# A change to a kernel

A Trainium2 kernel in raw Bass for eight cores. Each change is traced through the code before it is run; then its result is given, and at the end why.

## The inputs

From the reference program:

~~~python
kernel_name = 'mk_conv_preact_d1_conv_nhwc256_6165e3'
_drawn_inputs = setup_inputs
def setup_inputs(seed: int = 0):
    np.random.seed(seed)
    _w = jnp.asarray
    def _rec_inputs():
        import jax
        import jax.numpy as jnp
        _gk = jax.random.key(seed)
        x = 1.508e-05 + 1 * jax.random.normal(jax.random.fold_in(_gk, 1), (4, 256, 256, 256), jnp.float32)
        return x
    x = _rec_inputs()
    def _L0_conv_setup():
        import jax, jax.numpy as jnp
        import numpy as np
        DB4 = np.array([0.23037781330885523, 0.7148465705525415, 0.6308807679295904, -0.02798376941698385, -0.18703481171888114, 0.030841381835986965, 0.032883011666982945, -0.010597401784997278], dtype=np.float32)
        def _corr_valid(u, f):
            L = f.shape[0]
            B = int(np.prod(u.shape[:-1]))
            out = jax.lax.conv_general_dilated(u.reshape(B, 1, u.shape[-1]), f.reshape(1, 1, L), window_strides=(1,), padding='VALID', dimension_numbers=('NCW', 'OIW', 'NCW'))
            return out.reshape(u.shape[:-1] + (out.shape[-1],))
        def _recon_axis(s, w, h0, h1, axis):
            L = h0.shape[0]
            P = (L - 2) // 2 + 1
            x = jnp.stack([s, w])
            x = jnp.moveaxis(x, axis + 1, -1)
            N = x.shape[-1]
            x = jnp.concatenate([x[..., N - P:], x], axis=-1)[..., 1:]
            up = jnp.stack([jnp.zeros_like(x), x], axis=-1).reshape(x.shape[:-1] + (-1,))
            up = jnp.pad(up, [(0, 0)] * (up.ndim - 1) + [(0, 1)])
            y = _corr_valid(up[0], h0) + _corr_valid(up[1], h1)
            return jnp.moveaxis(y, -1, axis)
        key = jax.random.key(seed)
        x = jax.random.normal(key, (4, 256, 256, 256), dtype=jnp.float32)
        h = jnp.asarray(DB4)
        return {'x': x, 'h': h}
    _L0_conv_all = _L0_conv_setup()
    _L0_conv_in = {k: v for k, v in _L0_conv_all.items() if k in ('h', )}
    del _L0_conv_all
    return {
        "x": x,
        "L0_conv_h": _L0_conv_in["h"],
    }
def setup_inputs(seed=0):
    import zlib
    import numpy as np
    out = dict(_drawn_inputs(seed))
    spreads = {}
    factors = {}
    for name, (base, spread) in spreads.items():
        noise = np.random.default_rng([zlib.crc32(name.encode()), seed]).standard_normal(out[name].shape)
        drawn = base * np.exp(spread * noise) if base else spread * noise
        out[name] = jnp.asarray(drawn.astype(out[name].dtype))
    for name, factor in factors.items():
        out[name] = (out[name] * factor).astype(out[name].dtype)
    return out
~~~

## The kernel

This version passes the check below.

~~~python
from contextlib import ExitStack
import numpy as np
import concourse.bass as bass
from concourse import mybir
P = 128
HALF = P // 2
CORES = 8
B, H, W, C = 4, 256, 256, 256
TAPS = 8
GROUPS = 32
GC = C // GROUPS
EPS = 1e-5
REACH = TAPS // 2 - 1
CO = C // CORES
CIN = CO // 2 + REACH
CH = 2 * CIN
THIRDS = 3
SIX = 6
ONES = THIRDS * CH
KC = ONES + 1
PADS = 6
ONLY = GC - REACH
SR = 4
WP = 4
TILES = W // 2 // WP
QUARTERS = P // CO
STRIPS = H // 2 // SR // QUARTERS
POS = 4 * SR * WP
HALO = TAPS - 2
ROWS, COLS = 2 * SR, 2 * WP + HALO
OWN = 2 * WP * ROWS
N1 = COLS * ROWS
N2 = THIRDS * CO
CHUNK = W * ROWS
WIDTHS = (7, 7, 6, 6, 6)
RANGES = len(WIDTHS)
FIRST = [sum(WIDTHS[:j]) for j in range(RANGES)]
PRODUCTS = [-(-WIDTHS[j] * QUARTERS // 2 // THIRDS) for j in range(RANGES)]
PRODUCT0 = [sum(PRODUCTS[:j]) for j in range(RANGES + 1)]
PT = PRODUCT0[RANGES] * P
SHORT = [PRODUCT0[j + 1] - 1 for j in range(RANGES) if WIDTHS[j] * QUARTERS // 2 % THIRDS]
PIECE_AT = (0, 5, 10, 14, 18)
PART = {v: (2, 4) if v >= STRIPS - 2 else (2,) for v in range(STRIPS)}
UNITS = STRIPS
RING = 10
SHIFT_UNITS = UNITS // 2
SHIFT_AT = 3
SUMS_UNIT = UNITS - 2
STATS = [(0, 1), (2, 3), (4,), (5,), (6,), (7,), (), ()]
RS = 4
ALL = B * UNITS
FRONT = (RING % UNITS, RING % UNITS + 1)
FRONT_RANGES = 3
FRONT_PIECES = 3
BEHIND = ((), (), (), (0,), (1, 2, 3, 4))
BANKS_C, BANKS_HW = 3, 4
assert TILES == sum(WIDTHS) and max(WIDTHS) * OWN + N1 - OWN <= 512 and SHORT == [4, 9] and PT == 22 * P
RA, RB, RE = 5 * UNITS, UNITS, 8
NREC = RA + RB + RE
KINDS = 3
MASKS = KINDS + 1 + KINDS
GN = GC * H * W
FILL = CIN * UNITS * len(SHORT) * P
LE = (ONLY * H * W - PADS * UNITS * PT - FILL) // (P // 2)
NA, NB, NE = 256, 128, LE // RE // 2
assert 2 * (P // 2) * NE * RE == ONLY * H * W - PADS * UNITS * PT - FILL and KC + 2 * PADS < P
O_H, O_W = 0, 2 * ROWS
O_C = O_W + COLS
NCOEF = O_C + CO
F32 = mybir.dt.float32
ALU = mybir.AluOpType
ACT = mybir.ActivationFunctionType
AX = mybir.AxisListType
def tap_table():
    t = np.zeros((P, TAPS, NCOEF), np.float32)
    def put(p, col, high, d):
        if 0 <= d < TAPS:
            if high:
                t[p, TAPS - 1 - d, col] = 1.0 if d % 2 == 0 else -1.0
            else:
                t[p, d, col] = 1.0
    for p in range(P):
        strip, hh, hi, wh, wi = p // 64, p // 32 % 2, p // 8 % 4, p // 4 % 2, p % 4
        for phase in range(2):
            for n in range(ROWS):
                put(p, O_H + phase * ROWS + n, hh, n - 2 * hi + (0 if strip == phase else ROWS))
        for n in range(COLS):
            put(p, O_W + n, wh, n - 2 * wi)
        if p < ONES:
            c = p % CH
            for n in range(CO):
                put(p, O_C + n, c // CIN, n - 2 * (c % CIN - REACH))
    return t
def group_of():
    main = np.full(P, -1)
    for p in range(ONES):
        c = p % CH
        main[p] = 3 * (c // CIN) + (0 if c % CIN < REACH else 1 + (c % CIN - REACH) // GC)
    main[KC:KC + PADS], main[KC + PADS:KC + 2 * PADS] = 0, 3
    extra = np.where(np.arange(P) < P // 2, 0, 3)
    last = (THIRDS - 1) * CH
    short = np.where((np.arange(P) >= last) & (np.arange(P) < ONES), np.where(np.arange(P) - last < CIN, 0, 3), main)
    return main, short, extra
def group_masks():
    main, short, extra = group_of()
    a, b, e = ((group[:, None] == np.arange(SIX)) * (n / GN) for group, n in ((main, NA), (short, NB), (extra, NE)))
    whole = (main[:, None] == np.arange(SIX))
    part, rest = ((group[:, None] == np.arange(SIX)) for group in (short, extra))
    share = 2 * (RA // UNITS * SHIFT_UNITS * a.sum(0) + RB // UNITS * SHIFT_UNITS * b.sum(0) + RE * e.sum(0))
    return np.stack([a, b, e, whole, whole / share, part / share, rest / share], axis=1).astype(np.float32)
def third_masks():
    m = np.zeros((P, THIRDS), np.float32)
    for j in range(THIRDS):
        m[j * CH:(j + 1) * CH, j] = 1.0
    return m
def mean_matrix():
    return np.diag((np.arange(P) < ONES).astype(np.float32))
def wavelet_preact_kernel(nc, x, extra, resid_in, h, taps, gmasks, masks, ident, out):
    with ExitStack() as ctx:
        def sb(name, shape):
            return ctx.enter_context(nc.sbuf_tensor(name, shape, F32))
        def sem(name):
            return ctx.enter_context(nc.semaphore(name))
        x_ring = [sb(f"x_ring{s}", [P, PT]) for s in range(RING)]
        x_extra = sb("x_extra", [P, LE])
        resid = [sb(f"resid{s}", [P, CHUNK]) for s in range(RS)]
        z = sb("z", [P, TILES, QUARTERS * CO])
        stash = sb("stash", [P // 2, TILES, QUARTERS * CO])
        records = sb("records", [P, NREC, 6])
        taps_sb = sb("taps_sb", [P, TAPS, NCOEF])
        h_sb = sb("h_sb", [P, TAPS])
        gmask_sb = sb("gmask_sb", [P, MASKS, SIX])
        ones = sb("ones", [P, P])
        masks_sb = sb("masks_sb", [P, THIRDS])
        mean_mat = sb("mean_mat", [P, P])
        m_c = sb("m_c", [P, N2])
        m_hw = sb("m_hw", [P, 2, N1])
        mc_scaled = sb("mc_scaled", [P, N2])
        mc_full = [sb(f"mc_full{s}", [P, N2]) for s in range(2)]
        sums = sb("sums", [P, 2, KINDS])
        shares = sb("shares", [P, 2, KINDS, SIX])
        picked = sb("picked", [P, KINDS, KINDS, SIX])
        shift = sb("shift", [P, KINDS])
        dev = sb("dev", [P, 2, 2 * NREC])
        moments = sb("moments", [P, 2])
        var_neg = sb("var_neg", [P, 1])
        var_sb = sb("var_sb", [P, 1])
        std_sb = sb("std_sb", [P, 1])
        inv0 = sb("inv0", [P, 1])
        newton = sb("newton", [P, 1])
        warm = sb("warm", [P, 1])
        ps_c = [ctx.enter_context(nc.psum_tensor(f"ps_c{s}", [P, 512], F32)) for s in range(BANKS_C)]
        ps_hw = [ctx.enter_context(nc.psum_tensor(f"ps_hw{s}", [P, 512], F32)) for s in range(BANKS_HW)]
        ps_stat = ctx.enter_context(nc.psum_tensor("ps_stat", [P, 512], F32))
        consts_loaded = sem("consts_loaded")
        gmask_loaded = sem("gmask_loaded")
        mean_mat_loaded = sem("mean_mat_loaded")
        coef_ready = sem("coef_ready")
        dve_chain = sem("dve_chain")
        tap_done = sem("tap_done")
        recorded = sem("recorded")
        ones_ready = sem("ones_ready")
        x_loaded = [sem(f"x_loaded{s}") for s in range(RING)]
        part_loaded = {(v, piece): sem(f"part_loaded{v}_{piece}") for v in PART for piece in PART[v]}
        front_loaded = {u: sem(f"front_loaded{u}") for u in FRONT}
        extra_loaded = sem("extra_loaded")
        extra_used = sem("extra_used")
        resid_loaded = [sem(f"resid_loaded{s}") for s in range(RS)]
        stored = [sem(f"stored{s}") for s in range(RS)]
        last_stored = sem("last_stored")
        c_done = sem("c_done")
        stashed = sem("stashed")
        z_ready = sem("z_ready")
        z_first = sem("z_first")
        hw_done = sem("hw_done")
        added = sem("added")
        shift_shares_ready = sem("shift_shares_ready")
        shift_done = sem("shift_done")
        shares_ready = sem("shares_ready")
        moments_done = sem("moments_done")
        var_ready = sem("var_ready")
        std_ready = sem("std_ready")
        mc_scaled_ready = sem("mc_scaled_ready")
        mc_done = sem("mc_done")
        mc_ready = sem("mc_ready")
        def c_count(b, k, j):
            return (b * STRIPS + (0 if k < 2 else k)) * RANGES + (2 * j + k if k < 2 else j) + 1
        def z_count(b, k, j):
            if (b, k) == (0, 0):
                return j + 1
            return c_count(b, k, j) + (b - 1) * RANGES
        def unit_of(g):
            b, r = divmod(g, STRIPS * RANGES)
            return (b, r % 2, r // 2) if r < 2 * RANGES else (b, *divmod(r, RANGES))
        def hw_count(b, n, j):
            return (b * STRIPS + n) * RANGES + j + 1
        block = ctx.enter_context(nc.Block())
        @block.sync
        def _(sp):
            def load_x(v):
                if v >= RING:
                    sp.wait_ge(c_done, c_count(*divmod(v - RING, UNITS), RANGES - 1))
                at = PRODUCT0[FRONT_RANGES] * P if v >= RING and v % UNITS in FRONT else 0
                sp.dma_start(x_ring[v % RING][:, at:], x[v // UNITS, v % UNITS, :, at:]).then_inc(x_loaded[v % RING], 16)
            def load_front(v):
                sp.wait_ge(c_done, c_count(*divmod(v - RING, UNITS), FRONT_RANGES - 1))
                at = PRODUCT0[FRONT_RANGES] * P
                sp.dma_start(x_ring[v % RING][:, 0:at], x[v // UNITS, v % UNITS, :, 0:at]
                             ).then_inc(front_loaded[v % UNITS], 16)
            def load_extra(b):
                if b >= 1:
                    sp.wait_ge(extra_used, b)
                sp.dma_start(x_extra[:, :], extra[b]).then_inc(extra_loaded, 16)
            def load_resid(v):
                s = v % RS
                if v >= RS:
                    sp.wait_ge(stored[s], 16 * (v // RS))
                sp.dma_start(resid[s][:, :], resid_in[v // UNITS, v % UNITS]).then_inc(resid_loaded[s], 16)
            for v in range(UNITS):
                at = 0
                for piece in PART[v]:
                    cut = PIECE_AT[piece] * P
                    sp.dma_start(x_ring[v][:, at:cut], x[0, v, :, at:cut]).then_inc(part_loaded[v, piece], 16)
                    at = cut
                sp.dma_start(x_ring[v][:, at:], x[0, v, :, at:]).then_inc(x_loaded[v], 16)
                if v == 1:
                    load_extra(0)
                if v == 2:
                    sp.dma_start(gmask_sb[:, :, :], gmasks).then_inc(gmask_loaded, 16)
            sp.dma_start(h_sb[:, :], h.partition_broadcast(P)).then_inc(consts_loaded, 16)
            sp.dma_start(taps_sb[:, :, :], taps).then_inc(consts_loaded, 16)
            sp.dma_start(masks_sb[:, :], masks).then_inc(consts_loaded, 16)
            sp.dma_start(mean_mat[:, :], ident).then_inc(mean_mat_loaded, 16)
            for v in range(RS):
                load_resid(v)
            for v in range(UNITS, RING):
                load_x(v)
            for v in range(ALL):
                b, u = divmod(v, UNITS)
                if u == 0 and b + 1 < B:
                    load_extra(b + 1)
                if v + RING < ALL:
                    if u == 0:
                        for w in range(2):
                            load_front(v + RING + w)
                    load_x(v + RING)
                if v >= 3 and v - 3 + RS < ALL:
                    load_resid(v - 3 + RS)
            s = (ALL - 1) % RS
            for j, a, c in ((2, OWN, FIRST[3] * OWN), (3, FIRST[3] * OWN, FIRST[4] * OWN),
                            (4, FIRST[4] * OWN, CHUNK), (4, 0, OWN)):
                sp.wait_ge(added, RANGES * (ALL - 1) + j + 1)
                sp.dma_start(out[B - 1, UNITS - 1, :, a:c], resid[s][:, a:c]).then_inc(last_stored, 16)
            sp.wait_ge(last_stored, 4 * 16)
        @block.gpsimd
        def _(pool):
            pool.wait_ge(consts_loaded, 48)
            h_wide = h_sb[:, :].rearrange("p (t o) -> p t o", o=1).broadcast_to([P, TAPS, NCOEF])
            nc.gpsimd.tensor_tensor(taps_sb[:, :, :], taps_sb[:, :, :], h_wide, ALU.mult).then_inc(tap_done, 1)
            for step, n in enumerate((4, 2, 1)):
                pool.wait_ge(tap_done, step + 1)
                nc.gpsimd.tensor_tensor(taps_sb[:, 0:n, :], taps_sb[:, 0:n, :], taps_sb[:, n:2 * n, :], ALU.add
                                        ).then_inc(tap_done, 1)
            pool.wait_ge(tap_done, 4)
            coef = taps_sb[:, 0, :]
            for phase in range(2):
                a_w = coef[:, O_W:O_W + COLS].rearrange("p (w o) -> p w o", o=1).broadcast_to([P, COLS, ROWS])
                a_h = coef[:, O_H + phase * ROWS:O_H + (phase + 1) * ROWS].rearrange(
                    "p (o h) -> p o h", o=1).broadcast_to([P, COLS, ROWS])
                nc.gpsimd.tensor_tensor(m_hw[:, phase, :].rearrange("p (w h) -> p w h", h=ROWS), a_w, a_h, ALU.mult
                                        ).then_inc(coef_ready, 1)
            a_c = coef[:, O_C:].rearrange("p (o c) -> p o c", o=1).broadcast_to([P, THIRDS, CO])
            third = masks_sb[:, :].rearrange("p (j o) -> p j o", o=1).broadcast_to([P, THIRDS, CO])
            nc.gpsimd.tensor_tensor(m_c[:, :].rearrange("p (j c) -> p j c", c=CO), a_c, third, ALU.mult).then_inc(coef_ready, 1)
            for v in range(ALL - 1):
                pool.wait_ge(added, RANGES * (v + 1))
                pool.dma_start(out[v // UNITS, v % UNITS], resid[v % RS][:, :]).then_inc(stored[v % RS], 16)
            for s in range(RS):
                pool.wait_ge(stored[s], 16 * ((ALL - 1 - s + RS - 1) // RS))
        @block.tensor
        def _(pe):
            def group_sums(n):
                return nc.tensor.matmul(ps_stat[:, 0:n * KINDS * SIX], ones[:, :],
                                        shares[:, 0:n].rearrange("p m k g -> p (m k g)"), start=True, stop=True)
            def shift_sums(b):
                pe.wait_ge(shift_shares_ready, b + 1)
                group_sums(1).then_inc(shift_done, 1)
            def moment_sums(b):
                pe.wait_ge(shares_ready, b + 1)
                group_sums(2).then_inc(moments_done, 1)
            def channel_matrix(b):
                pe.wait_ge(mc_scaled_ready, b + 1)
                nc.tensor.matmul(ps_stat[:, 0:N2], mean_mat[:, :], mc_scaled[:, :], start=True, stop=True
                                 ).then_inc(mc_done, 1)
            def channels(b, k, j):
                v = b * UNITS + k
                if j == 0:
                    if b and k in FRONT:
                        pe.wait_ge(front_loaded[k], 16 * b)
                    pe.wait_ge(x_loaded[v % RING], 16 * (v // RING + 1))
                    if k == 0:
                        pe.wait_ge(mc_ready, b + 1)
                g = c_count(b, k, j) - 1
                if g >= BANKS_C:
                    before = unit_of(g - BANKS_C)
                    if before[:2] == (0, 1):
                        pe.wait_ge(z_first, before[2] + 1)
                    else:
                        pe.wait_ge(z_ready, z_count(*before))
                for n in range(PRODUCTS[j]):
                    q = PRODUCT0[j] + n
                    for at in range(0, P, HALF):
                        mm = nc.tensor.matmul(ps_c[g % BANKS_C][at:at + HALF, n * N2:(n + 1) * N2],
                                              x_ring[v % RING][0:KC, q * P + at:q * P + at + HALF],
                                              mc_full[b % 2][0:KC, :], start=True, stop=True)
                mm.then_inc(c_done, 1)
            def in_halves(b, n, j):
                return b + 1 == B or n + 1 == STRIPS or (b, n) == (0, 0) or j >= 3
            def rows_columns(b, n, j):
                if (b, n) == (0, 0):
                    pe.wait_ge(z_ready, z_count(0, 0, j))
                    pe.wait_ge(z_first, j + 1)
                else:
                    pe.wait_ge(z_ready, z_count(b, n + 1, j))
                g = hw_count(b, n, j) - 1
                if g >= BANKS_HW:
                    pe.wait_ge(added, g - BANKS_HW + 1)
                step = HALF if in_halves(b, n, j) else P
                for i in range(WIDTHS[j]):
                    for at in range(0, P, step):
                        mm = nc.tensor.matmul(ps_hw[g % BANKS_HW][at:at + step, i * OWN:i * OWN + N1],
                                              z[:, FIRST[j] + i, at:at + step], m_hw[:, (n + 1) % 2, :],
                                              start=i == 0, stop=i == WIDTHS[j] - 1, skip_group_check=True)
                mm.then_inc(hw_done, 1)
            def idle(count):
                for i in range(count):
                    nc.tensor.matmul(ps_hw[0][:, 0:P], ones[:, :], ones[:, :], start=True, stop=True)
            pe.wait_ge(ones_ready, 1)
            shift_sums(0)
            pe.wait_ge(recorded, UNITS - 1)
            idle(20)
            moment_sums(0)
            idle(12)
            channel_matrix(0)
            pe.wait_ge(coef_ready, 3)
            for j in range(RANGES + 1):
                if j < RANGES:
                    for k in range(2):
                        channels(0, k, j)
                if j:
                    rows_columns(0, 0, j - 1)
            for b in range(B):
                for n in range(STRIPS):
                    if n == SHIFT_AT and b + 1 < B:
                        shift_sums(b + 1)
                    if n == SUMS_UNIT and b + 1 < B:
                        moment_sums(b + 1)
                    for j in range(RANGES):
                        if (b, n) != (0, 0):
                            rows_columns(b, n, j)
                        if n + 1 == STRIPS and b + 1 < B:
                            if j == 0:
                                channel_matrix(b + 1)
                            for r in ((), (0,), (1,), (2,), (3, 4))[j]:
                                for k in range(2):
                                    channels(b + 1, k, r)
                        if n + 2 < STRIPS:
                            for r in (j,) if b + 1 == B else BEHIND[j]:
                                channels(b, n + 2, r)
        @block.scalar
        def _(act):
            act.wait_ge(gmask_loaded, 16)
            nc.scalar.activation(warm[:, :], gmask_sb[:, 0, 0:1], ACT.Sqrt)
            def put_range(b, k, j):
                act.wait_ge(c_done, c_count(b, k, j))
                if k >= 2:
                    act.wait_ge(hw_done, hw_count(b, k - 2, j))
                elif b:
                    act.wait_ge(hw_done, hw_count(b - 1, STRIPS - 1, j))
                src = ps_c[(c_count(b, k, j) - 1) % BANKS_C]
                a, n = k % 2 * 64, WIDTHS[j] * 2
                to = z[a:a + 64, FIRST[j]:FIRST[j] + WIDTHS[j], :].rearrange("p t (r q c) -> p (t r) q c", r=2, q=2)
                for q in range(2):
                    ins = nc.scalar.activation(to[:, :, q, :], src[q * 64:q * 64 + 64, 0:n * CO].rearrange(
                        "p (n c) -> p n c", c=CO), ACT.Copy)
                ins.then_inc(z_ready, 1)
            def keep_first(b, j):
                act.wait_ge(z_ready, z_count(b, 0, j))
                t0, t1 = FIRST[j], FIRST[j] + WIDTHS[j]
                nc.scalar.activation(stash[:, t0:t1, :].rearrange("p t c -> p (t c)"),
                                     z[0:64, t0:t1, :].rearrange("p t c -> p (t c)"), ACT.Copy).then_inc(stashed, 1)
            def put_kept(b, j):
                act.wait_ge(stashed, b * RANGES + j + 1)
                act.wait_ge(hw_done, hw_count(b, STRIPS - 2, j))
                t0, t1, c = FIRST[j], FIRST[j] + WIDTHS[j], (QUARTERS - 1) * CO
                nc.scalar.activation(z[0:64, t0:t1, 0:c], stash[:, t0:t1, CO:], ACT.Copy)
                nc.scalar.activation(z[0:64, t0:t1, c:], stash[:, t0:t1, 0:CO], ACT.Copy).then_inc(z_ready, 1)
            def std(b):
                act.wait_ge(var_ready, b + 1)
                nc.scalar.activation(std_sb[:, :], var_sb[:, :], ACT.Sqrt).then_inc(std_ready, 1)
            std(0)
            for b in range(B):
                for j in range(RANGES):
                    for k in range(1 if b == 0 else 2):
                        put_range(b, k, j)
                    keep_first(b, j)
                for k in range(2, STRIPS):
                    for j in range(RANGES):
                        put_range(b, k, j)
                for j in range(RANGES):
                    put_kept(b, j)
                    if j == 2 and b + 1 < B:
                        std(b + 1)
        @block.vector
        def _(dve):
            count = [0]
            def link(ins):
                count[0] += 1
                ins.then_inc(dve_chain, 1)
                dve.wait_ge(dve_chain, count[0])
            def record(r, view):
                return nc.vector.bn_stats(records[:, r, :], view)
            def unit_stats(v, piece):
                u = v % UNITS
                tiles = x_ring[v % RING]
                q = PIECE_AT[piece]
                parts = [] if v not in PART else [0, *PART[v]]
                if piece in parts[:-1]:
                    dve.wait_ge(part_loaded[v, parts[parts.index(piece) + 1]], 16)
                if v >= UNITS and u in FRONT and piece == 0:
                    dve.wait_ge(front_loaded[u], 16 * (v // UNITS))
                if piece == (FRONT_PIECES if v >= UNITS and u in FRONT else (parts or [0])[-1]):
                    dve.wait_ge(x_loaded[v % RING], 16 * (v // RING + 1))
                if piece == 1:
                    short = tiles[:, :].rearrange("p (q n) -> p q n", n=P)[:, SHORT[0]:SHORT[1] + 1:SHORT[1] - SHORT[0], :]
                    record(RA + u, short)
                ins = record(5 * u + piece, tiles[:, q * P:(q + 4) * P])
                if piece == 4:
                    ins.then_inc(recorded, 1)
            def extra_stats(b):
                dve.wait_ge(extra_loaded, 16 * (b + 1))
                for n in range(RE):
                    ins = record(RA + RB + n, x_extra[:, n * 2 * NE:(n + 1) * 2 * NE])
                ins.then_inc(extra_used, 1)
            rec = records[:, :, :].rearrange("p k (s r) -> p r (k s)", r=3)
            kinds = ((0, 2 * RA, NA), (2 * RA, 2 * (RA + RB), NB), (2 * (RA + RB), 2 * NREC, NE))
            def sum_kinds(m, src, units):
                for n, (k0, k1, _) in enumerate(kinds):
                    k1 = k0 + (k1 - k0) // UNITS * units if n < 2 else k1
                    ins = nc.vector.tensor_reduce(sums[:, 0:m, n:n + 1], src[:, :, k0:k1], AX.X, ALU.add)
                link(ins)
                shape = [P, m, KINDS, SIX]
                each = sums[:, 0:m, :].rearrange("p m (k o) -> p m k o", o=1).broadcast_to(shape)
                share = gmask_sb[:, 0:KINDS, :].rearrange("p (o k) g -> p o k g", o=1).broadcast_to(shape)
                return nc.vector.tensor_tensor(shares[:, 0:m], each, share, ALU.mult)
            def pick(of_all, group, n, to):
                link(nc.vector.tensor_tensor(picked[:, 0:n], of_all, group, ALU.mult))
                link(nc.vector.tensor_reduce(to, picked[:, 0:n], AX.XY, ALU.add))
            def sum_shift(b):
                dve.wait_ge(recorded, b * UNITS + SHIFT_UNITS)
                sum_kinds(1, rec[:, 1:2], SHIFT_UNITS).then_inc(shift_shares_ready, 1)
            def pick_shift(b):
                dve.wait_ge(shift_done, b + 1)
                shape = [P, KINDS, KINDS, SIX]
                of_all = ps_stat[:, 0:KINDS * SIX].rearrange("p (o k g) -> p o k g", o=1, k=KINDS).broadcast_to(shape)
                group = gmask_sb[:, KINDS + 1:, :].rearrange("p m (o g) -> p m o g", o=1).broadcast_to(shape)
                pick(of_all, group, KINDS, shift[:, :])
            def sum_moments(b):
                dve.wait_ge(recorded, (b + 1) * UNITS)
                for n, (k0, k1, _) in enumerate(kinds):
                    ins = nc.vector.tensor_scalar(dev[:, 0, k0:k1], rec[:, 1, k0:k1], shift[:, n:n + 1], None, ALU.subtract)
                link(ins)
                link(nc.vector.tensor_tensor(dev[:, 1, :], dev[:, 0, :], dev[:, 0, :], ALU.mult))
                for k0, k1, n in kinds:
                    ins = nc.vector.scalar_tensor_tensor(out=dev[:, 1, k0:k1], in0=rec[:, 2, k0:k1], scalar=1.0 / n,
                                                         in1=dev[:, 1, k0:k1], op0=ALU.mult, op1=ALU.add)
                link(ins)
                sum_kinds(2, dev, UNITS).then_inc(shares_ready, 1)
            def variance(b):
                dve.wait_ge(moments_done, b + 1)
                shape = [P, 2, KINDS, SIX]
                of_all = ps_stat[:, 0:2 * KINDS * SIX].rearrange("p (m k g) -> p m k g", m=2, k=KINDS)
                group = gmask_sb[:, 3:4, :].rearrange("p m (o g) -> p m o g", o=1).broadcast_to(shape)
                pick(of_all, group, 2, moments[:, :])
                link(nc.vector.scalar_tensor_tensor(out=var_neg[:, :], in0=moments[:, 0:1], scalar=moments[:, 0:1],
                                                    in1=moments[:, 1:2], op0=ALU.mult, op1=ALU.subtract))
                nc.vector.tensor_scalar(var_sb[:, :], var_neg[:, :], -1.0, EPS, ALU.mult, ALU.add).then_inc(var_ready, 1)
                if b == 0:
                    dve.wait_ge(mean_mat_loaded, 16)
                nc.vector.tensor_scalar(mean_mat[:, ONES:ONES + 1], shift[:, 0:1], moments[:, 0:1], -1.0, ALU.add, ALU.mult)
            def scale_matrix(b):
                if b == 0:
                    dve.wait_ge(coef_ready, 3)
                dve.wait_ge(std_ready, b + 1)
                link(nc.vector.reciprocal(inv0[:, :], std_sb[:, :]))
                link(nc.vector.scalar_tensor_tensor(out=newton[:, :], in0=var_sb[:, :], scalar=inv0[:, 0:1], in1=inv0[:, :],
                                                    op0=ALU.mult, op1=ALU.mult))
                link(nc.vector.tensor_scalar(newton[:, :], newton[:, :], -0.5, 1.5, ALU.mult, ALU.add))
                nc.vector.tensor_scalar(mc_scaled[:, :], m_c[:, :], newton[:, 0:1], inv0[:, 0:1], ALU.mult, ALU.mult
                                        ).then_inc(mc_scaled_ready, 1)
            def matrix_out(b):
                dve.wait_ge(mc_done, b + 1)
                nc.vector.tensor_copy(mc_full[b % 2][:, :], ps_stat[:, 0:N2]).then_inc(mc_ready, 1)
            def put_first(j):
                dve.wait_ge(c_done, c_count(0, 1, j))
                src, n = ps_c[(c_count(0, 1, j) - 1) % BANKS_C], WIDTHS[j] * 2
                to = z[64:128, FIRST[j]:FIRST[j] + WIDTHS[j], :].rearrange("p t (r q c) -> p (t r) q c", r=2, q=2)
                for q in range(2):
                    ins = nc.vector.tensor_copy(to[:, :, q, :], src[q * 64:q * 64 + 64, 0:n * CO].rearrange(
                        "p (n c) -> p n c", c=CO))
                ins.then_inc(z_first, 1)
            def add_range(b, n, j):
                v = b * UNITS + n
                if j == 0:
                    dve.wait_ge(resid_loaded[v % RS], 16 * (v // RS + 1))
                g = hw_count(b, n, j) - 1
                dve.wait_ge(hw_done, g + 1)
                if j:
                    dve.wait_ge(added, g)
                src, a = ps_hw[g % BANKS_HW], FIRST[j] * OWN
                own, all_of = WIDTHS[j] * OWN, (WIDTHS[j] - 1) * OWN + N1
                size = all_of if j + 1 < RANGES else own
                r = resid[v % RS][:, a:a + size]
                ins = nc.vector.tensor_tensor(r, src[:, 0:size], r, ALU.add)
                if j + 1 == RANGES:
                    r = resid[v % RS][:, 0:all_of - own]
                    ins = nc.vector.tensor_tensor(r, src[:, own:all_of], r, ALU.add)
                ins.then_inc(added, 1)
            nc.vector.memset(ones[:, :], 1.0).then_inc(ones_ready, 1)
            for u in range(UNITS):
                for piece in range(5):
                    unit_stats(u, piece)
                if u == 1:
                    extra_stats(0)
                if u + 1 == SHIFT_UNITS:
                    dve.wait_ge(gmask_loaded, 16)
                    sum_shift(0)
                if u == SHIFT_UNITS:
                    pick_shift(0)
            sum_moments(0)
            variance(0)
            scale_matrix(0)
            matrix_out(0)
            for j in range(2):
                put_first(j)
            for b in range(B):
                following = b + 1 < B
                for n in range(STRIPS):
                    ahead = n == SUMS_UNIT and following
                    for j in range(RANGES):
                        add_range(b, n, j)
                        if (b, n) == (0, 0) and j + 2 < RANGES:
                            put_first(j + 2)
                        if ahead and j == 2:
                            variance(b + 1)
                            scale_matrix(b + 1)
                        if following and n == SUMS_UNIT + 1 and j == 0:
                            matrix_out(b + 1)
                        if following and (b, n) != (0, 0):
                            for u in STATS[n]:
                                for piece in (range(2 * j, min(2 * j + 2, RANGES)) if u + 1 == UNITS else (j,)):
                                    unit_stats((b + 1) * UNITS + u, piece)
                        if following and n + 1 == SUMS_UNIT and j == 2:
                            sum_moments(b + 1)
                        if following and n == SHIFT_AT and j == 2:
                            pick_shift(b + 1)
                    if (b, n) == (0, 0):
                        for j in range(RANGES):
                            for u in STATS[0]:
                                unit_stats(UNITS + u, j)
                    if n == 0 and following:
                        extra_stats(b + 1)
                    if n + 2 == SHIFT_AT and following:
                        sum_shift(b + 1)
def lay_out(x, core):
    lows = [(core * CO // 2 - REACH + i) % (C // 2) for i in range(CIN)]
    chans = lows + [C // 2 + c for c in lows]
    first = lows[0] // GC * GC
    only = [[base + first + i for i in range(ONLY)] for base in (0, C // 2)]
    xs = np.zeros((B, UNITS, P, PT), np.float32)
    extra = np.zeros((B, P, LE), np.float32)
    parts = x.reshape(B, 2, QUARTERS // 2, 2, STRIPS, SR, 2, TILES, WP, C)
    own = parts[..., chans].transpose(0, 4, 9, 7, 2, 3, 1, 5, 6, 8)
    own = np.ascontiguousarray(own).reshape(B, STRIPS, CH, TILES * QUARTERS // 2, P)
    for j in range(RANGES):
        d0, d1 = FIRST[j] * QUARTERS // 2, (FIRST[j] + WIDTHS[j]) * QUARTERS // 2
        for third in range(THIRDS):
            d = own[:, :, :, d0 + third:d1:THIRDS]
            c0 = PRODUCT0[j] * P
            xs[:, :, third * CH:(third + 1) * CH, c0:c0 + d.shape[3] * P] = d.reshape(B, STRIPS, CH, -1)
    xs[:, :, ONES] = 1.0
    for g, wanted in enumerate(only):
        flat = x[..., wanted].reshape(B, -1)
        n = PADS * UNITS * PT
        a = KC + g * PADS
        xs[:, :, a:a + PADS, :] = flat[:, 0:n].reshape(B, UNITS, PADS, PT)
        a = (THIRDS - 1) * CH + g * CIN
        blocks = flat[:, n:n + FILL].reshape(B, UNITS, CIN, len(SHORT), P)
        for i, q in enumerate(SHORT):
            xs[:, :, a:a + CIN, q * P:(q + 1) * P] = blocks[:, :, :, i]
        extra[:, g * (P // 2):(g + 1) * (P // 2)] = flat[:, n + FILL:].reshape(B, P // 2, LE)
    own = x[..., core * CO:(core + 1) * CO]
    r = np.concatenate([own[:, ROWS:], own[:, :ROWS]], axis=1).reshape(B, QUARTERS, STRIPS, ROWS, W, CO)
    r = np.ascontiguousarray(r.transpose(0, 2, 1, 5, 4, 3)).reshape(B, UNITS, P, CHUNK)
    return xs, extra, r
def build_program():
    nc = bass.Bass("TRN2", target_bir_lowering=False)
    def dram(name, shape, kind="ExternalInput"):
        return nc.dram_tensor(name, shape, F32, kind=kind).ap()
    wavelet_preact_kernel(
        nc, dram("x", [B, UNITS, P, PT]), dram("extra", [B, P, LE]),
        dram("resid_in", [B, UNITS, P, CHUNK]), dram("h", [TAPS]), dram("taps", [P, TAPS, NCOEF]),
        dram("gmasks", [P, MASKS, SIX]), dram("masks", [P, THIRDS]), dram("ident", [P, P]),
        dram("out", [B, UNITS, P, CHUNK], "ExternalOutput"))
    return nc
def kernel(x, L0_conv_h):
    from concourse.bass_utils import run_bass_kernel_spmd
    x = np.ascontiguousarray(x)
    h = np.ascontiguousarray(L0_conv_h)
    consts = {"h": h, "taps": tap_table(), "gmasks": group_masks(), "masks": third_masks(), "ident": mean_matrix()}
    maps = []
    for core in range(CORES):
        xs, extra, r = lay_out(x, core)
        maps.append({"x": xs, "extra": extra, "resid_in": r, **consts})
    res = run_bass_kernel_spmd(build_program(), maps, core_ids=list(range(CORES)))
    out = np.empty((B, H, W, C), np.float32)
    for core in range(CORES):
        o = res.results[core]["out"].reshape(B, STRIPS, QUARTERS, CO, W, ROWS)
        o = o.transpose(0, 2, 1, 5, 4, 3).reshape(B, H, W, CO)
        out[:, ROWS:, :, core * CO:(core + 1) * CO] = o[:, :-ROWS]
        out[:, :ROWS, :, core * CO:(core + 1) * CO] = o[:, -ROWS:]
    return out
~~~

## The check

Each version is built for the chip and then run in the instruction-level simulator with its race detector on. The run must end, and the outputs must be finite and agree with the reference within bounds. A version can fail by a data race, a semaphore race, a deadlock, NaN or inf, wrong values, a read of memory that it has not written, or a refusal by the build. The simulator fills memory that was never written with NaN and refuses most reads of bytes that still belong to an earlier tile.

## Change 1, to the kernel above

~~~diff
--- before.py
+++ after.py
@@ -49,6 +49,8 @@
 STATS = [(0, 1), (2, 3), (4,), (5,), (6,), (7,), (), ()]
 RS = 4
 ALL = B * UNITS
+SLICES = (0, 64, 32, 96)
+ROWS_OF = P // len(SLICES)
 FRONT = (RING % UNITS, RING % UNITS + 1)
 FRONT_RANGES = 3
 FRONT_PIECES = 3
@@ -160,13 +162,13 @@
         tap_done = sem("tap_done")
         recorded = sem("recorded")
         ones_ready = sem("ones_ready")
-        x_loaded = [sem(f"x_loaded{s}") for s in range(RING)]
+        x_loaded = [[sem(f"x_loaded{s}_{i}") for i in range(len(SLICES))] for s in range(RING)]
         part_loaded = {(v, piece): sem(f"part_loaded{v}_{piece}") for v in PART for piece in PART[v]}
-        front_loaded = {u: sem(f"front_loaded{u}") for u in FRONT}
+        front_loaded = {u: [sem(f"front_loaded{u}_{i}") for i in range(len(SLICES))] for u in FRONT}
         extra_loaded = sem("extra_loaded")
         extra_used = sem("extra_used")
-        resid_loaded = [sem(f"resid_loaded{s}") for s in range(RS)]
-        stored = [sem(f"stored{s}") for s in range(RS)]
+        resid_loaded = [[sem(f"resid_loaded{s}_{i}") for i in range(len(SLICES))] for s in range(RS)]
+        stored = [[sem(f"stored{s}_{i}") for i in range(len(SLICES))] for s in range(RS)]
         last_stored = sem("last_stored")
         c_done = sem("c_done")
         stashed = sem("stashed")
@@ -192,6 +194,13 @@
         def unit_of(g):
             b, r = divmod(g, STRIPS * RANGES)
             return (b, r % 2, r // 2) if r < 2 * RANGES else (b, *divmod(r, RANGES))
+        def wait_x(engine, v):
+            for i in range(len(SLICES)):
+                if i == 0 or v >= UNITS:
+                    engine.wait_ge(x_loaded[v % RING][i], 16 * (v // RING + (i == 0 or v % RING >= UNITS)))
+        def wait_front(engine, b, u):
+            for i in range(len(SLICES)):
+                engine.wait_ge(front_loaded[u][i], 16 * b)
         def hw_count(b, n, j):
             return (b * STRIPS + n) * RANGES + j + 1
         block = ctx.enter_context(nc.Block())
@@ -201,28 +210,35 @@
                 if v >= RING:
                     sp.wait_ge(c_done, c_count(*divmod(v - RING, UNITS), RANGES - 1))
                 at = PRODUCT0[FRONT_RANGES] * P if v >= RING and v % UNITS in FRONT else 0
-                sp.dma_start(x_ring[v % RING][:, at:], x[v // UNITS, v % UNITS, :, at:]).then_inc(x_loaded[v % RING], 16)
+                for i, row in enumerate(SLICES):
+                    rows = slice(row, row + ROWS_OF)
+                    sp.dma_start(x_ring[v % RING][rows, at:], x[v // UNITS, v % UNITS, rows, at:]
+                                 ).then_inc(x_loaded[v % RING][i], 16)
             def load_front(v):
                 sp.wait_ge(c_done, c_count(*divmod(v - RING, UNITS), FRONT_RANGES - 1))
                 at = PRODUCT0[FRONT_RANGES] * P
-                sp.dma_start(x_ring[v % RING][:, 0:at], x[v // UNITS, v % UNITS, :, 0:at]
-                             ).then_inc(front_loaded[v % UNITS], 16)
+                for i, row in enumerate(SLICES):
+                    rows = slice(row, row + ROWS_OF)
+                    sp.dma_start(x_ring[v % RING][rows, 0:at], x[v // UNITS, v % UNITS, rows, 0:at]
+                                 ).then_inc(front_loaded[v % UNITS][i], 16)
             def load_extra(b):
                 if b >= 1:
                     sp.wait_ge(extra_used, b)
                 sp.dma_start(x_extra[:, :], extra[b]).then_inc(extra_loaded, 16)
             def load_resid(v):
                 s = v % RS
-                if v >= RS:
-                    sp.wait_ge(stored[s], 16 * (v // RS))
-                sp.dma_start(resid[s][:, :], resid_in[v // UNITS, v % UNITS]).then_inc(resid_loaded[s], 16)
+                for i, row in enumerate(SLICES):
+                    rows = slice(row, row + ROWS_OF)
+                    if v >= RS:
+                        sp.wait_ge(stored[s][i], 16 * (v // RS))
+                    sp.dma_start(resid[s][rows, :], resid_in[v // UNITS, v % UNITS, rows]).then_inc(resid_loaded[s][i], 16)
             for v in range(UNITS):
                 at = 0
                 for piece in PART[v]:
                     cut = PIECE_AT[piece] * P
                     sp.dma_start(x_ring[v][:, at:cut], x[0, v, :, at:cut]).then_inc(part_loaded[v, piece], 16)
                     at = cut
-                sp.dma_start(x_ring[v][:, at:], x[0, v, :, at:]).then_inc(x_loaded[v], 16)
+                sp.dma_start(x_ring[v][:, at:], x[0, v, :, at:]).then_inc(x_loaded[v][0], 16)
                 if v == 1:
                     load_extra(0)
                 if v == 2:
@@ -274,9 +290,12 @@
             nc.gpsimd.tensor_tensor(m_c[:, :].rearrange("p (j c) -> p j c", c=CO), a_c, third, ALU.mult).then_inc(coef_ready, 1)
             for v in range(ALL - 1):
                 pool.wait_ge(added, RANGES * (v + 1))
-                pool.dma_start(out[v // UNITS, v % UNITS], resid[v % RS][:, :]).then_inc(stored[v % RS], 16)
+                for i, row in enumerate(SLICES):
+                    rows = slice(row, row + ROWS_OF)
+                    pool.dma_start(out[v // UNITS, v % UNITS, rows], resid[v % RS][rows, :]).then_inc(stored[v % RS][i], 16)
             for s in range(RS):
-                pool.wait_ge(stored[s], 16 * ((ALL - 1 - s + RS - 1) // RS))
+                for i in range(len(SLICES)):
+                    pool.wait_ge(stored[s][i], 16 * ((ALL - 1 - s + RS - 1) // RS))
         @block.tensor
         def _(pe):
             def group_sums(n):
@@ -296,8 +315,8 @@
                 v = b * UNITS + k
                 if j == 0:
                     if b and k in FRONT:
-                        pe.wait_ge(front_loaded[k], 16 * b)
-                    pe.wait_ge(x_loaded[v % RING], 16 * (v // RING + 1))
+                        wait_front(pe, b, k)
+                    wait_x(pe, v)
                     if k == 0:
                         pe.wait_ge(mc_ready, b + 1)
                 g = c_count(b, k, j) - 1
@@ -428,9 +447,9 @@
                 if piece in parts[:-1]:
                     dve.wait_ge(part_loaded[v, parts[parts.index(piece) + 1]], 16)
                 if v >= UNITS and u in FRONT and piece == 0:
-                    dve.wait_ge(front_loaded[u], 16 * (v // UNITS))
+                    wait_front(dve, v // UNITS, u)
                 if piece == (FRONT_PIECES if v >= UNITS and u in FRONT else (parts or [0])[-1]):
-                    dve.wait_ge(x_loaded[v % RING], 16 * (v // RING + 1))
+                    wait_x(dve, v)
                 if piece == 1:
                     short = tiles[:, :].rearrange("p (q n) -> p q n", n=P)[:, SHORT[0]:SHORT[1] + 1:SHORT[1] - SHORT[0], :]
                     record(RA + u, short)
@@ -512,7 +531,8 @@
             def add_range(b, n, j):
                 v = b * UNITS + n
                 if j == 0:
-                    dve.wait_ge(resid_loaded[v % RS], 16 * (v // RS + 1))
+                    for i in range(len(SLICES)):
+                        dve.wait_ge(resid_loaded[v % RS][i], 16 * (v // RS + 1))
                 g = hw_count(b, n, j) - 1
                 dve.wait_ge(hw_done, g + 1)
                 if j:
~~~

### Trace

1. Hunks in order.
 - Constants: `SLICES = (0, 64, 32, 96)`, `ROWS_OF = 32`.
 - Semaphores: `x_loaded` grows from 10 to 10×4, `front_loaded` 2 to 2×4, `resid_loaded` 4 to 4×4, `stored` 4 to 4×4.
 - Helpers `wait_x` and `wait_front`.
 - SP: `load_x`, `load_front` and `load_resid` become four DMAs each of 32 partitions. The first eight units keep whole loads, counted on `x_loaded[v][0]`.
 - Pool: four stores per unit, and sixteen final waits.
 - PE: `channels` uses the helpers.
 - DVE: `unit_stats` uses the helpers, and `add_range` waits on four semaphores.

2. Do the slices cover the tile? The rows are 0–31, 64–95, 32–63 and 96–127, so all 128 appear once and no two overlap. The same `rows` indexes SBUF and DRAM in each DMA, so no row moves. Shapes in `load_x`: SBUF `[32, PT-at]`, DRAM `x[b, u, rows, at:]`, also `[32, PT-at]`. In `load_resid`, `resid_in[b, u, rows]` leaves `[32, 2048]` against `resid[s][rows, :]`. The stores match in the same way.

3. Are there enough semaphores?
 - First group up to `ones_ready`: 8.
 - `x_loaded` 40. `part_loaded` has 6×1 + 2×2 = 10. `front_loaded` 8.
 - Extra 2, `resid_loaded` 16, `stored` 16.
 - `last_stored` to `added`: 7. `shift_shares_ready` to `mc_ready`: 9.
 - Sum: 116. The core has 256. The Trainium skill does not say how many the builder keeps, but 140 remain beyond these.

4. Counts of `x_loaded`, slots 0–7. Unit v < 8 raises only index 0, to 16. `wait_x` for v < 8 takes only i = 0 and waits for 16·(0+True) = 16. Unit 10 (slot 0) raises all four: index 0 to 32, indices 1–3 to 16. Its wait is 16·(1+1) = 32 for i = 0. For i = 1–3 `v % RING >= UNITS` is 0 >= 8, False, so 16. Unit 20: 48 and 32, which match; unit 30: 64 and 48, which match. Slot 7 gets units 7, 17 and 27; unit 27 has index 0 at 48 and the others at 32, and the wait gives 48 and 32.

5. Slots 8 and 9. Units 8 and 9 go through `load_x` in `for v in range(UNITS, RING)`, so all four indices reach 16. `v >= UNITS` admits all i, and 16·(0+True) = 16. Unit 18: 32 on each, and 16·(1+True) = 32. Unit 28: 48. No wait exceeds its increments, and none is short of the load it guards.

6. Front halves. `load_front(v + RING + w)` runs for v = 0, 8, 16: units 10/11, 18/19, 26/27. At v = 24, 34 < 32 is false. `front_loaded[2]` and `[3]` therefore reach 16, 32, 48 on every index, and the waits `16 * b` for b = 1, 2, 3 agree. The front DMA covers columns 0 to 14·128 and `load_x` covers the rest. DVE piece 0 waits for the front, and piece 3 (`PIECE_AT[3]` = 14) calls `wait_x`. Piece 1 also reads products 4 and 9, both below 14. PE waits for both halves at j = 0.

7. Could two in-flight loads share one slice semaphore, so that a mixture of engine increments meets a wait? Unit v+10 is issued after `c_done` of unit v, whose matmuls follow PE's `wait_x(pe, v)` on every index that unit v raised. For the front, unit 18 waits for unit 8's third range. That range follows `mc_ready` for b = 1, which needs all statistics of batch 1, so DVE has already waited for unit 10's four front counts. Each semaphore thus has one load outstanding.

8. Does a slice overwrite data still being read? The last readers of a slot are PE matmuls and DVE `bn_stats`. `load_x` waits for the last range of the old unit; the statistics came before `mc_ready`. `load_front` waits for range 2, and ranges 3 and 4 read products 14–21, outside the front columns. For units 0–7, whose whole-tile loads wrote all rows, the later slices 1–3 are held by the same `c_done` wait, which lies before the first slice DMA on SP. PE's wait on index 0 means the whole load landed, and DVE waited for the part loads before `mc_ready`.

9. Residual ring. Slice i of unit v waits `stored[s][i] >= 16*(v//RS)`. Unit 4: 16, raised by unit 0's store of the same rows. Unit 31: 112, after units 3, 7, …, 27. A store of rows 64–95 may still be reading when rows 0–31 are reloaded, but those partitions are disjoint. A store needs `added >= 5(v+1)`, so DVE has finished the whole tile.

10. Does DVE start with all rows loaded? `add_range` at j = 0 waits for all four indices at 16·(v//4+1): 16 for unit 0, 128 for unit 31, after eight loads per slot. Later ranges follow on the same queue. Is a `stored` count mixed? The store of unit v+4 follows its add, which follows its four loads, each behind unit v's matching store. One is outstanding per index.

11. Final Pool waits. s = 0: (31+3)//4 = 8 stores, units 0–28. s = 3: 31//4 = 7, units 3–27. Each index receives that many. Unit 31 is stored by SP under `last_stored`, unchanged, over all rows after their adds.

12. Deadlock? SP's waits are in their old positions, each asking for an event that already had to occur. Four slice waits replace one, and Pool issues all four stores without waiting between them. No new cycle appears.

13. DMA legality. 32 partitions divide by 16, so k = 16 with two rows per engine, far below 65,535 descriptors. Every completion adds 16. Stores from Pool are plain fp32 copies. SBUF allocation is unchanged.

14. No fault emerged. The riskiest new access is the partial reload of `resid` while sibling stores are in flight, closed by `sp.wait_ge(stored[s][i], 16 * (v // RS))` together with identical `rows`. The uneven `x_loaded` history is closed by `(i == 0 or v % RING >= UNITS)`. The forecast is a pass; residual doubt lies in builder limits on semaphores or queued DMAs.

Verdict before the run: it passes the check (chance of passing: 93 in 100).

### Result

The version passed the check. It also gave the right result on a Trainium2 chip.

## Why change 1 passed

A near version failed with a semaphore race:

~~~text
SemaphoreRace: SP (I-74) waits for semaphore $130 resid_loaded0 >= 16, which can be met by SP (I-70) (incremented it to 16) and also by SP (I-73) (incremented it to 64): on hardware the wait may pass after either.
~~~

From that version to this one (the hunks that bear on the fault; 4 others are left out):

~~~diff
--- before.py
+++ after.py
@@ -160,10 +163,11 @@
         recorded = sem("recorded")
         ones_ready = sem("ones_ready")
-        x_loaded = [sem(f"x_loaded{s}") for s in range(RING)]
+        x_loaded = [[sem(f"x_loaded{s}_{i}") for i in range(len(SLICES))] for s in range(RING)]
         part_loaded = {(v, piece): sem(f"part_loaded{v}_{piece}") for v in PART for piece in PART[v]}
+        front_loaded = {u: [sem(f"front_loaded{u}_{i}") for i in range(len(SLICES))] for u in FRONT}
         extra_loaded = sem("extra_loaded")
         extra_used = sem("extra_used")
-        resid_loaded = [sem(f"resid_loaded{s}") for s in range(RS)]
-        stored = [sem(f"stored{s}") for s in range(RS)]
+        resid_loaded = [[sem(f"resid_loaded{s}_{i}") for i in range(len(SLICES))] for s in range(RS)]
+        stored = [[sem(f"stored{s}_{i}") for i in range(len(SLICES))] for s in range(RS)]
         last_stored = sem("last_stored")
         c_done = sem("c_done")
@@ -191,8 +195,11 @@
             b, r = divmod(g, STRIPS * RANGES)
             return (b, r % 2, r // 2) if r < 2 * RANGES else (b, *divmod(r, RANGES))
-        def x_count(v):
-            return 16 if v < UNITS else 16 * SLICES * (v // RING) + (16 if v % RING < UNITS else 16 * SLICES)
-        def resid_count(v):
-            return 16 * SLICES * (v // RS + 1)
+        def wait_x(engine, v):
+            for i in range(len(SLICES)):
+                if i == 0 or v >= UNITS:
+                    engine.wait_ge(x_loaded[v % RING][i], 16 * (v // RING + (i == 0 or v % RING >= UNITS)))
+        def wait_front(engine, b, u):
+            for i in range(len(SLICES)):
+                engine.wait_ge(front_loaded[u][i], 16 * b)
         def hw_count(b, n, j):
             return (b * STRIPS + n) * RANGES + j + 1
@@ -200,25 +207,30 @@
         @block.sync
         def _(sp):
-            def load_x(v, behind):
+            def load_x(v):
                 if v >= RING:
                     sp.wait_ge(c_done, c_count(*divmod(v - RING, UNITS), RANGES - 1))
-                for i in range(SLICES):
-                    if behind:
-                        sp.wait_ge(behind[0], behind[1] - 16 * (SLICES - 1 - i))
-                    rows = slice(i * ROWS_OF, (i + 1) * ROWS_OF)
-                    sp.dma_start(x_ring[v % RING][rows, :], x[v // UNITS, v % UNITS, rows]).then_inc(x_loaded[v % RING], 16)
+                at = PRODUCT0[FRONT_RANGES] * P if v >= RING and v % UNITS in FRONT else 0
+                for i, row in enumerate(SLICES):
+                    rows = slice(row, row + ROWS_OF)
+                    sp.dma_start(x_ring[v % RING][rows, at:], x[v // UNITS, v % UNITS, rows, at:]
+                                 ).then_inc(x_loaded[v % RING][i], 16)
+            def load_front(v):
+                sp.wait_ge(c_done, c_count(*divmod(v - RING, UNITS), FRONT_RANGES - 1))
+                at = PRODUCT0[FRONT_RANGES] * P
+                for i, row in enumerate(SLICES):
+                    rows = slice(row, row + ROWS_OF)
+                    sp.dma_start(x_ring[v % RING][rows, 0:at], x[v // UNITS, v % UNITS, rows, 0:at]
+                                 ).then_inc(front_loaded[v % UNITS][i], 16)
             def load_extra(b):
                 if b >= 1:
                     sp.wait_ge(extra_used, b)
                 sp.dma_start(x_extra[:, :], extra[b]).then_inc(extra_loaded, 16)
-            def load_resid(v, behind):
+            def load_resid(v):
                 s = v % RS
-                if v >= RS:
-                    sp.wait_ge(stored[s], 16 * SLICES * (v // RS))
-                for i in range(SLICES):
-                    if behind:
-                        sp.wait_ge(behind[0], behind[1] - 16 * (SLICES - 1 - i))
-                    rows = slice(i * ROWS_OF, (i + 1) * ROWS_OF)
-                    sp.dma_start(resid[s][rows, :], resid_in[v // UNITS, v % UNITS, rows]).then_inc(resid_loaded[s], 16)
+                for i, row in enumerate(SLICES):
+                    rows = slice(row, row + ROWS_OF)
+                    if v >= RS:
+                        sp.wait_ge(stored[s][i], 16 * (v // RS))
+                    sp.dma_start(resid[s][rows, :], resid_in[v // UNITS, v % UNITS, rows]).then_inc(resid_loaded[s][i], 16)
             for v in range(UNITS):
                 at = 0
@@ -236,25 +248,19 @@
             sp.dma_start(masks_sb[:, :], masks).then_inc(consts_loaded, 16)
             sp.dma_start(mean_mat[:, :], ident).then_inc(mean_mat_loaded, 16)
-            load_resid(0, None)
-            for v in range(1, RS):
-                load_resid(v, (resid_loaded[v - 1], 16 * SLICES))
-            load_x(UNITS, (resid_loaded[RS - 1], 16 * SLICES))
-            for v in range(UNITS + 1, RING):
-                load_x(v, (x_loaded[v - 1], x_count(v - 1)))
+            for v in range(RS):
+                load_resid(v)
+            for v in range(UNITS, RING):
+                load_x(v)
             for v in range(ALL):
                 b, u = divmod(v, UNITS)
                 if u == 0 and b + 1 < B:
                     load_extra(b + 1)
-                w = v - 3 + RS
                 if v + RING < ALL:
-                    if RS <= w - 1:
-                        load_x(v + RING, (resid_loaded[(w - 1) % RS], resid_count(w - 1)))
-                    else:
-                        load_x(v + RING, (x_loaded[(v + RING - 1) % RING], x_count(v + RING - 1)))
-                if RS <= w < ALL:
-                    if v + RING < ALL:
-                        load_resid(w, (x_loaded[v % RING], x_count(v + RING)))
-                    else:
-                        load_resid(w, (resid_loaded[(w - 1) % RS], resid_count(w - 1)))
+                    if u == 0:
+                        for w in range(2):
+                            load_front(v + RING + w)
+                    load_x(v + RING)
+                if v >= 3 and v - 3 + RS < ALL:
+                    load_resid(v - 3 + RS)
             s = (ALL - 1) % RS
             for j, a, c in ((2, OWN, FIRST[3] * OWN), (3, FIRST[3] * OWN, FIRST[4] * OWN),
@@ -285,11 +291,10 @@
             for v in range(ALL - 1):
                 pool.wait_ge(added, RANGES * (v + 1))
-                for i in range(SLICES):
-                    if i >= 2:
-                        pool.wait_ge(stored[v % RS], 16 * SLICES * (v // RS) + 16 * (i - 1))
-                    rows = slice(i * ROWS_OF, (i + 1) * ROWS_OF)
-                    pool.dma_start(out[v // UNITS, v % UNITS, rows], resid[v % RS][rows, :]).then_inc(stored[v % RS], 16)
+                for i, row in enumerate(SLICES):
+                    rows = slice(row, row + ROWS_OF)
+                    pool.dma_start(out[v // UNITS, v % UNITS, rows], resid[v % RS][rows, :]).then_inc(stored[v % RS][i], 16)
             for s in range(RS):
-                pool.wait_ge(stored[s], 16 * SLICES * ((ALL - 1 - s + RS - 1) // RS))
+                for i in range(len(SLICES)):
+                    pool.wait_ge(stored[s][i], 16 * ((ALL - 1 - s + RS - 1) // RS))
         @block.tensor
         def _(pe):
@@ -523,5 +532,6 @@
                 v = b * UNITS + n
                 if j == 0:
-                    dve.wait_ge(resid_loaded[v % RS], resid_count(v))
+                    for i in range(len(SLICES)):
+                        dve.wait_ge(resid_loaded[v % RS][i], 16 * (v // RS + 1))
                 g = hw_count(b, n, j) - 1
                 dve.wait_ge(hw_done, g + 1)
~~~

The easiest place to break was the completion counting once one transfer became four. Each slice index has its own semaphore, and its earlier transfer is waited for before the next is issued. `load_resid` waits `stored[s][i], 16 * (v // RS)`; that store follows `added`, and `add_range` first waits on all four `resid_loaded[v % RS][i]`. In `x_ring`, `load_x` waits for `c_done`, which follows `wait_x`. The term `(i == 0 or v % RING >= UNITS)` fits slots 0–7, whose first load raises index 0 only.

The near version put four slices on one `resid_loaded[s]`, which reaches 64. Its `load_resid(1, …)` waited for `behind[1] - 16 * (SLICES - 1 - i)`, 64 − 48 = 16 at i = 0. The message names that wait (SP I-74, `resid_loaded0 >= 16`) and says that I-70 or I-73 can meet it. The rule, from the DMA skill page: transfers in flight on one semaphore mix their engines' increments, so a partial total identifies no transfer. Here those `behind` waits are gone. The Pool wait `16 * (i - 1)` on the shared `stored` was likely the same kind of fault (not run) and is gone too. No wait in this version asks for part of a total to which several outstanding transfers contribute.

The trace in hindsight. Step 7 decided it for `x_ring` and the front, with steps 9 and 10 for the residual ring: one transfer outstanding per semaphore. Step 8 has one loose sentence: "PE's wait on index 0 means the whole load landed". For units 0–7 that index is raised by the DMA of columns `at:`; the earlier columns arrive under `part_loaded`. They are safe because DVE waits for those before `mc_ready`, as the trace's next clause says. The recounts of 116 semaphores, of 8 and 7 stores, and of the last waits 112 and 128 hold. The open doubts over builder limits on semaphores and queued DMAs are settled: the version built and ran, on the chip too.

To carry over. When one DMA is split into slices, check that no wait asks for part of a total to which several outstanding DMAs contribute. Give each slice its own semaphore and recount slots whose first load was not split.
